# A change to a kernel

A Trainium2 kernel in Tile for eight cores. Each change is traced through the code before it is run; then its result is given, and at the end why.

## The inputs

From the reference program:

~~~python
kernel_name = 'mk_xattn_ffn_d1_seqx_r4_84ec20'
~~~

The reference program's inputs, by name, type and shape, before any split over the cores:

~~~text
x: bfloat16 [32, 112, 512]
ctx_2048: bfloat16 [32, 375, 512]
mask_BxSxS2_ff0: bfloat16 [32, 112, 375]
L0_xattn_wq: bfloat16 [512, 512]
L0_xattn_bq: bfloat16 [512]
L0_xattn_wk: bfloat16 [512, 512]
L0_xattn_bk: bfloat16 [512]
L0_xattn_wv: bfloat16 [512, 512]
L0_xattn_bv: bfloat16 [512]
L0_xattn_wo: bfloat16 [512, 512]
L0_xattn_bo: bfloat16 [512]
L0_ffn_gate_up_proj: bfloat16 [8, 704, 512]
L0_ffn_down_proj: bfloat16 [8, 512, 352]
L0_ffn_router_w: bfloat16 [8, 512]
~~~

## The kernel

This version passes the check below.

~~~python
import contextlib
import numpy as np
from concourse import mybir
import concourse.bass as bass
from concourse.masks import make_identity
from concourse.libnrt import logical_to_physical_core_id, get_dma_mask_from_physical, PhysicalAddress
BF = mybir.dt.bfloat16
F16 = mybir.dt.float16
F32 = mybir.dt.float32
I32 = mybir.dt.int32
AF = mybir.ActivationFunctionType
OP = mybir.AluOpType
AX = mybir.AxisListType
ET = mybir.EngineType
NB, N, C, L, H, D = 4, 112, 512, 375, 16, 32
E, HID = 8, 352
LP = 384
LC = [128, 128, 119]
MAGIC = 1536.0
ISD = float(np.float32(1.0 / np.sqrt(D)))
SHIFT = 36.0
SUM_LO, SUM_HI = 1e-26, 1e35
MASK_HI, MASK_LO, MASK_OFF = 4.0, -80.0, -1000.0
FORCE_SLOW = False
def input_shard_spec():
    A = ("core_a", "core_b", "hbm")
    return {"x": (A, None, None), "ctx_2048": (A, None, None), "mask_BxSxS2_ff0": (A, None, None)}
def kernel(tc, ins, outs):
    nc = tc.nc
    out = outs[0]
    x, ctx, mask = ins["x"], ins["ctx_2048"], ins["mask_BxSxS2_ff0"]
    W = {k: ins["L0_xattn_" + k] for k in ("wq", "wk", "wv", "wo", "bq", "bk", "bv", "bo")}
    gup, dp, rw = ins["L0_ffn_gate_up_proj"], ins["L0_ffn_down_proj"], ins["L0_ffn_router_w"]
    outr = out.rearrange("(r b) n c -> r b n c", b=NB)
    pieces = [(0, 2), (2, 3), (3, 4)]
    gath = [nc.dram_tensor(f"gath{b0}", [8, b1 - b0, N, C], BF) for b0, b1 in pieces]
    with contextlib.ExitStack() as st:
        cst = st.enter_context(tc.sbuf_pool(name="cst", bufs=1))
        psM = st.enter_context(tc.psum_pool(name="psM", bufs=2))
        psT = st.enter_context(tc.psum_pool(name="psT", bufs=2))
        sb = st.enter_context(tc.sbuf_pool(name="att", bufs=1))
        gT = cst.tile([128, E, 4, 2 * HID], BF, name="gT")
        dT = cst.tile([128, E, 3, C], BF, name="dT")
        x1 = cst.tile([N, NB, C], F32, name="x1")
        hT = cst.tile([128, 4, NB * N], BF, name="hT")
        cwT = cst.tile([E, NB * N], BF, name="cwT")
        identb = cst.tile([128, 128], BF, name="identb")
        identh = cst.tile([128, 128], F16, name="identh")
        identf = cst.tile([128, 128], F32, name="identf")
        onesf = cst.tile([128, 128], F32, name="onesf")
        sp = contextlib.ExitStack()
        pr = sp.enter_context(tc.sbuf_pool(name="prep", bufs=1))
        xn = sb.tile([N, NB, C], BF, name="xn")
        ofa = sb.tile([128, NB * C], F32, name="ofa")
        wo_n = ofa[:, :2 * C].bitcast(BF).rearrange("p (j c) -> p j c", j=4)
        wo_q = ofa[:, 2 * C:].bitcast(F16).rearrange("p (j c) -> p j c", j=4)
        wn = {"wq": pr.tile([128, 4, C], BF, name="n_wq"), "wo": wo_n}
        wT = {k: sb.tile([128, 4, C], BF, name="T_" + k) for k in ("wk", "wv", "wo")}
        wT["wq"] = pr.tile([128, 4, C], BF, name="T_wq")
        cTs = sb.tile([128, NB, 4, LP], BF, name="cT")
        cT = [cTs[:, b] for b in range(NB)]
        cO = [0, 0, 0, LP - L]
        ctxf = ctx.rearrange("b l c -> (b l) c")
        mk = sb.tile([N, NB, LP], BF, name="mk")
        pb = pr.tile([128, 2, 4], BF, name="pb")
        bvb = sb.tile([128, C], BF, name="bvb")
        bob = sb.tile([128, C], BF, name="bob")
        rwn = sb.tile([E, C], BF, name="rwn")
        nc.gpsimd.memset(mk[:, :, L:], 0.0)
        make_identity(nc, identb[:])
        nc.sync.dma_start(out=xn[:], in_=x.rearrange("b n c -> n b c"))
        nc.scalar.dma_start(out=wn["wq"][:], in_=W["wq"].rearrange("(j p) c -> p j c", p=128))
        def load_ctx(b):
            nc.sync.dma_start_transpose(out=cT[b], in_=ctxf[b * L - cO[b]:b * L - cO[b] + LP])
        nc.sync.dma_start_transpose(out=wT["wk"][:], in_=W["wk"][:, :])
        load_ctx(0)
        nc.sync.dma_start_transpose(out=wT["wv"][:], in_=W["wv"][:, :])
        load_ctx(1)
        nc.sync.dma_start(out=wn["wo"], in_=W["wo"].rearrange("(j p) c -> p j c", p=128))
        nc.sync.dma_start(out=mk[:, :, :L], in_=mask.rearrange("b n l -> n b l"))
        load_ctx(2)
        load_ctx(3)
        for e in range(E):
            nc.sync.dma_start_transpose(out=gT[:, e], in_=gup[e])
            nc.sync.dma_start_transpose(out=dT[:, e, 0:2], in_=dp[e, :, 0:256])
            nc.sync.dma_start_transpose(out=dT[:, e, 2:3], in_=dp[e, :, 224:352])
        nc.gpsimd.dma_start(out=pb[:, 0], in_=W["bq"].rearrange("(j p) -> p j", p=128))
        nc.gpsimd.dma_start(out=pb[:, 1], in_=W["bk"].rearrange("(j p) -> p j", p=128))
        nc.gpsimd.dma_start(out=rwn[:], in_=rw[:, :])
        nc.gpsimd.dma_start(out=bob[:], in_=W["bo"][:].partition_broadcast(128))
        nc.gpsimd.dma_start(out=bvb[:], in_=W["bv"][:].partition_broadcast(128))
        nc.vector.tensor_copy(out=identh[:], in_=identb[:])
        nc.vector.tensor_copy(out=identf[:], in_=identb[:])
        nc.gpsimd.memset(onesf[:], 1.0)
        consts = cst.tile([128, 4], F32, name="consts")
        nc.gpsimd.memset(consts[:, 0:1], -SHIFT)
        nc.gpsimd.memset(consts[:, 1:2], -MAGIC)
        nc.gpsimd.memset(consts[:, 2:3], float(np.e))
        nc.gpsimd.memset(consts[:, 3:4], MAGIC)
        mhalf = cst.tile([128, 4], F32, name="mhalf")
        nc.gpsimd.memset(mhalf[:], -0.5)
        okone = cst.tile([128, 1], BF, name="okone")
        nc.gpsimd.memset(okone[:], 1.0)
        iot = cst.tile([128, E], F32, name="iot")
        for e in range(E):
            nc.gpsimd.memset(iot[:, e:e + 1], float(e))
        kT = sb.tile([128, NB, 4, LP], BF, name="kT")
        V = sb.tile([128, 3, NB * H, D + 1], BF, name="V")
        qT = sb.tile([128, NB, 4, N], BF, name="qT")
        for b in range(NB):
            nc.gpsimd.memset(kT[:, b, :, L:], 0.0)
        for k in range(3):
            nc.gpsimd.memset(V[:, k, :, D:], 1.0)
        rsum = sb.tile([N, NB, H], F32, name="rsum")
        def quant_scales(pool, am, rows, ncol, tag):
            s = pool.tile([128, ncol], F32, name="s_" + tag)
            inv = pool.tile([128, ncol], F32, name="i_" + tag)
            nc.vector.tensor_scalar(out=s[:rows], in0=am, scalar1=1.0 / 127.0, scalar2=1e-8, op0=OP.mult, op1=OP.max)
            nc.vector.reciprocal(out=inv[:rows], in_=s[:rows])
            return s, inv
        T = dict(PE=0.0, ACT=0.0, DVE=0.0, POOL=0.0)
        R = {}
        taken = dict(mm=0, tr=0, S=0, gu=0)
        depth = dict(mm=2, tr=2, S=2, gu=3)
        streams = []
        HOP = 0.2
        def slot(kind):
            return f"{kind}.{taken[kind] % depth[kind]}"
        def take(kind):
            t = slot(kind)
            taken[kind] += 1
            R.pop(t, None)
            return t
        def use(eng, us, *made):
            T[eng] += us
            for t in made:
                R[t] = T[eng] + HOP
        def reset():
            top = max(T.values())
            for e in T:
                T[e] = top
            for kind in depth:
                for i in range(depth[kind]):
                    R[f"{kind}.{i}"] = 0.0
        def begins(want):
            eng, deps = want
            t = T[eng]
            for d in deps:
                d = d() if callable(d) else slot(d) if d in depth else d
                if d not in R:
                    return None
                t = max(t, R[d])
            return t
        def step(stream):
            eng, t = stream[1][0], begins(stream[1])
            T[eng] = t
            stream[1] = next(stream[2], None)
            if stream[1] is None:
                streams.remove(stream)
        def start(pri, task):
            want = next(task, None)
            if want is not None:
                streams.append([pri, want, task])
                streams.sort(key=lambda x: x[0])
        def run_all():
            while streams:
                able = [(begins(x[1]), x) for x in streams]
                able = [x for x in able if x[0] is not None]
                first = min(x[0] for x in able)
                step(next(x for t, x in able if t <= first + 0.25))
        def tick():
            again = True
            while again:
                again = False
                for x in list(streams):
                    t = begins(x[1])
                    if t is not None and t <= T["PE"] + 0.15:
                        step(x)
                        again = True
        def mm_tile():
            return psM.tile([128, C], F32, name="mm")
        def fold_max(src, rows, op1, op2, dst, tag):
            f1 = pr.tile([128, 4, 256], BF, name="f1")
            f2 = pr.tile([128, 4, 128], BF, name="f2")
            nc.vector.tensor_tensor(out=f1[:rows], in0=src[:rows, :, :256], in1=src[:rows, :, 256:], op=op1)
            nc.vector.tensor_tensor(out=f2[:rows], in0=f1[:rows, :, :128], in1=f1[:rows, :, 128:], op=op2)
            nc.vector.tensor_reduce(out=dst, in_=f2[:rows], axis=AX.X, op=op2)
        sw, inv_w, qh_w = {}, {}, {}
        def w_absmax(k):
            f = pr.tile([128, 4, C], BF, name="wf")
            nc.scalar.activation(out=f[:], in_=wn[k][:], func=AF.Abs)
            return f
        def w_scales(k, f):
            am = sb.tile([128, 4], F32, name="am_" + k)
            fold_max(f, 128, OP.max, OP.max, am[:], k)
            sw[k], inv_w[k] = quant_scales(sb, am[:], 128, 4, k)
        def w_quant(k, js, on_act=True):
            if k not in qh_w:
                qh_w[k] = pr.tile([128, 4, C], F16, name="qh")
            for j in js:
                if on_act:
                    nc.scalar.activation(out=qh_w[k][:, j], in_=wn[k][:, j], func=AF.Identity, bias=consts[:, 3:4], scale=inv_w[k][:, j:j + 1])
                else:
                    nc.vector.tensor_scalar(out=qh_w[k][:, j], in0=wn[k][:, j], scalar1=inv_w[k][:, j:j + 1], scalar2=MAGIC, op0=OP.mult, op1=OP.add)
        def w_transpose(k, ch):
            t = psT.tile([128, 2, C], F16, name="tr")
            for cj in range(2):
                for oj in range(4):
                    nc.tensor.transpose(t[:, cj, oj * 128:(oj + 1) * 128], qh_w[k][:, oj, (2 * ch + cj) * 128:(2 * ch + cj + 1) * 128], identh[:])
            nc.scalar.activation(out=wT[k][:, 2 * ch:2 * ch + 2], in_=t[:], func=AF.Identity, bias=consts[:, 1:2])
        def projK(b, o):
            p, t = mm_tile(), f"k{b}.{o}"
            free = take("mm")
            for k in range(4):
                nc.tensor.matmul(p[:, :L], lhsT=wT["wk"][:, k, o * 128:(o + 1) * 128], rhs=cT[b][:, k, cO[b]:cO[b] + L], start=(k == 0), stop=(k == 3))
            use("PE", 0.77, t)
            eng = "DVE" if b and T["DVE"] + 0.3 < T["ACT"] else "ACT"
            yield eng, [t]
            if eng == "DVE":
                nc.vector.tensor_scalar(out=kT[:, b, o, :L], in0=p[:, :L], scalar1=biasf[:, 1, o:o + 1], scalar2=None, op0=OP.add)
            else:
                nc.scalar.activation(out=kT[:, b, o, :L], in_=p[:, :L], func=AF.Identity, bias=biasf[:, 1, o:o + 1])
            use(eng, 0.5, free, f"K{b}.{o}")
        def projV(b, k):
            p, t = mm_tile(), f"v{b}.{k}"
            free = take("mm")
            for kk in range(4):
                nc.tensor.matmul(p[:LC[k]], lhsT=cT[b][:, kk, cO[b] + k * 128:cO[b] + k * 128 + LC[k]], rhs=wT["wv"][:, kk], start=(kk == 0), stop=(kk == 3))
            pv3 = p[:LC[k]].rearrange("p (h d) -> p h d", d=D)
            use("PE", 1.05, t)
            yield "DVE", [t]
            nc.vector.tensor_tensor(out=V[:LC[k], k, b * H:(b + 1) * H, :D], in0=pv3, in1=bvb[:LC[k]].rearrange("p (h d) -> p h d", d=D), op=OP.add)
            use("DVE", 0.6, free, f"V{b}.{k}")
        ms = contextlib.ExitStack()
        ms.enter_context(tc.manual_schedule(engines={ET.PE, ET.Activation, ET.DVE, ET.Pool, ET.SP}))
        biasf = sb.tile([128, 2, 4], F32, name="biasf")
        nc.gpsimd.tensor_scalar(out=biasf[:, 1], in0=pb[:, 1], scalar1=1.0, scalar2=None, op0=OP.mult)
        nc.gpsimd.tensor_scalar(out=biasf[:, 0], in0=pb[:, 0], scalar1=ISD, scalar2=None, op0=OP.mult)
        wf = w_absmax("wq")
        st6 = pr.tile([N, NB, 6], F32, name="st6")
        mv = sb.tile([N, NB, 2], F32, name="mv")
        for b in range(NB):
            nc.vector.bn_stats(out=st6[:, b], in_=xn[:, b])
        for b in range(NB):
            nc.vector.bn_aggr(out=mv[:, b], in_=st6[:, b])
        rstd = pr.tile([N, NB], F32, name="rstd")
        nc.vector.tensor_scalar(out=rstd[:], in0=mv[:, :, 1], scalar1=1e-5, scalar2=None, op0=OP.add)
        nc.gpsimd.tensor_tensor(out=rstd[:], in0=rstd[:], in1=mhalf[:N], op=OP.pow)
        w_scales("wq", wf)
        mx = pr.tile([N, 2, NB], F32, name="mx")
        fold_max(xn, N, OP.max, OP.max, mx[:, 0], "a")
        fold_max(xn, N, OP.min, OP.min, mx[:, 1], "b")
        a2 = pr.tile([N, 2, NB], F32, name="a2")
        nc.vector.tensor_tensor(out=a2[:, 0], in0=mx[:, 0], in1=mv[:, :, 0], op=OP.subtract)
        nc.vector.tensor_tensor(out=a2[:, 1], in0=mv[:, :, 0], in1=mx[:, 1], op=OP.subtract)
        aa = pr.tile([N, NB], F32, name="aa")
        nc.vector.tensor_tensor(out=aa[:], in0=a2[:, 0], in1=a2[:, 1], op=OP.max)
        nc.vector.tensor_tensor(out=aa[:], in0=aa[:], in1=rstd[:], op=OP.mult)
        sx, ivx = quant_scales(sb, aa[:], N, NB, "x")
        nc.vector.tensor_tensor(out=ivx[:N], in0=ivx[:N], in1=rstd[:], op=OP.mult)
        qb = pr.tile([N, NB], F32, name="qb")
        nc.vector.tensor_tensor(out=qb[:], in0=ivx[:N], in1=mv[:, :, 0], op=OP.mult)
        nc.vector.tensor_scalar(out=qb[:], in0=qb[:], scalar1=-1.0, scalar2=MAGIC, op0=OP.mult, op1=OP.add)
        qx = pr.tile([N, NB, C], F16, name="qx")
        for b in range(NB):
            nc.vector.tensor_scalar(out=qx[:, b], in0=xn[:, b], scalar1=ivx[:N, b:b + 1], scalar2=qb[:, b:b + 1], op0=OP.mult, op1=OP.add)
        dg = pr.tile([N, NB, N], F32, name="dg")
        for b in range(NB):
            nc.gpsimd.tensor_scalar(out=dg[:, b], in0=identf[:N, :N], scalar1=sx[:N, b:b + 1], scalar2=ISD, op0=OP.mult, op1=OP.mult)
        w_quant("wq", (0, 1))
        list(projK(0, 0))
        list(projK(0, 1))
        w_quant("wq", (2, 3))
        list(projK(0, 2))
        list(projK(0, 3))
        w_transpose("wq", 0)
        w_transpose("wq", 1)
        xT = pr.tile([128, 4, NB * N], BF, name="xT")
        for half in range(2):
            t = psT.tile([128, 2, C], F16, name="tr")
            for jj in range(2):
                for b in range(NB):
                    nc.tensor.transpose(t[:, jj, b * N:(b + 1) * N], qx[:, b, (2 * half + jj) * 128:(2 * half + jj + 1) * 128], identh[:N, :N])
            if half == 0:
                nc.vector.tensor_scalar(out=xT[:, 0:2], in0=t[:, :, :NB * N], scalar1=-MAGIC, scalar2=None, op0=OP.add)
            else:
                nc.scalar.activation(out=xT[:, 2:4], in_=t[:, :, :NB * N], func=AF.Identity, bias=consts[:, 1:2])
        sxp = mm_tile()
        nc.tensor.matmul(sxp[:, :NB * N], lhsT=onesf[:N], rhs=dg[:].rearrange("p b n -> p (b n)"), start=True, stop=True)
        sxb = pr.tile([128, NB * N], F32, name="sxb")
        nc.vector.tensor_copy(out=sxb[:], in_=sxp[:, :NB * N])
        for o in range(4):
            p = mm_tile()
            for k in range(4):
                nc.tensor.matmul(p[:, :NB * N], lhsT=wT["wq"][:, k, o * 128:(o + 1) * 128], rhs=xT[:, k], start=(k == 0), stop=(k == 3))
            qf = pr.tile([128, NB * N], F32, name="qf", bufs=2)
            nc.vector.scalar_tensor_tensor(out=qf[:], in0=p[:, :NB * N], scalar=sw["wq"][:, o:o + 1], in1=sxb[:], op0=OP.mult, op1=OP.mult)
            nc.scalar.activation(out=qT[:, :, o], in_=qf[:].rearrange("p (b n) -> p b n", n=N), func=AF.Identity, bias=biasf[:, 0, o:o + 1])
        rwT = sb.tile([128, 4, E], BF, name="rwT")
        rwp = psT.tile([128, 2, C], BF, name="tr")
        for j in range(4):
            nc.tensor.transpose(rwp[:, 0, j * E:(j + 1) * E], rwn[:, j * 128:(j + 1) * 128], identb[:E, :E])
        nc.vector.tensor_copy(out=rwT[:], in_=rwp[:, 0, :4 * E].rearrange("p (j e) -> p j e", e=E))
        sp.close()
        wk3 = st.enter_context(tc.sbuf_pool(name="wk3", bufs=2, reuse_waits="tile"))
        swo = sb.tile([128, C], F32, name="swo")
        def prep_wo():
            am = sb.tile([128, 4], F32, name="am_wo")
            yield "DVE", ["wo"]
            for j in range(4):
                nc.vector.tensor_reduce(out=am[:, j:j + 1], in_=wn["wo"][:, j], axis=AX.X, op=OP.max, apply_absolute_value=True)
                use("DVE", 0.6)
                yield "DVE", []
            s, inv = quant_scales(sb, am[:], 128, 4, "wo")
            use("DVE", 0.5)
            for j in range(4):
                nc.vector.tensor_scalar(out=wo_q[:, j], in0=wn["wo"][:, j], scalar1=inv[:, j:j + 1], scalar2=MAGIC, op0=OP.mult, op1=OP.add)
            use("DVE", 0.9, "wo_q")
            dgo = wk3.tile([128, C], F32, name="yf", bufs=1)
            yield "POOL", ["wo_q"]
            for j in range(4):
                nc.gpsimd.tensor_scalar(out=dgo[:, j * 128:(j + 1) * 128], in0=identf[:], scalar1=s[:, j:j + 1], scalar2=None, op0=OP.mult)
            use("POOL", 2.3, "dgo")
            for ch in range(2):
                yield "PE", ["wo_q", "tr"]
                free = take("tr")
                t = psT.tile([128, 2, C], F16, name="tr")
                for cj in range(2):
                    for oj in range(4):
                        nc.tensor.transpose(t[:, cj, oj * 128:(oj + 1) * 128], wo_q[:, oj, (2 * ch + cj) * 128:(2 * ch + cj + 1) * 128], identh[:])
                use("PE", 0.5, "wo_t")
                yield "ACT", ["wo_t"]
                nc.scalar.activation(out=wT["wo"][:, 2 * ch:2 * ch + 2], in_=t[:], func=AF.Identity, bias=consts[:, 1:2])
                use("ACT", 0.95, free)
            yield "PE", ["mm", "dgo"]
            free = take("mm")
            swp = mm_tile()
            nc.tensor.matmul(swp[:], lhsT=onesf[:], rhs=dgo[:], start=True, stop=True)
            use("PE", 1.05, "swp")
            yield "ACT", ["swp"]
            nc.scalar.copy(out=swo[:], in_=swp[:])
            use("ACT", 0.53, free, "wo_done")
            for b in range(NB):
                yield "POOL", []
                nc.gpsimd.tensor_tensor(out=x1[:, b], in0=xn[:, b], in1=bob[:N], op=OP.add)
                use("POOL", 1.1, f"xb{b}")
        def small(n, cols, dt=F32):
            return wk3.tile([N, cols], dt, name=n)
        def post(b, slow=False):
            q = "s" if slow else b
            yield "DVE", [f"of{q}.0", f"of{q}.1"]
            of = ofa[:N, bass.ds(b * C, C)]
            x1b = x1[:, bass.ds(b, 1), :].rearrange("p o c -> p (o c)")
            am = small("am", 1)
            nc.vector.tensor_reduce(out=am[:], in_=of, axis=AX.X, op=OP.max, apply_absolute_value=True)
            use("DVE", 0.6)
            yield "DVE", []
            so, ivo = quant_scales(wk3, am[:], N, 1, "o")
            qo = wk3.tile([N, C], F16, name="qo")
            nc.vector.tensor_scalar(out=qo[:], in0=of, scalar1=ivo[:N], scalar2=MAGIC, op0=OP.mult, op1=OP.add)
            use("DVE", 0.85, f"qo{q}")
            yield "PE", [f"qo{q}", "tr"]
            free = take("tr")
            t = psT.tile([128, 2, C], F16, name="tr")
            for j in range(4):
                nc.tensor.transpose(t[:, 0, j * N:(j + 1) * N], qo[:, j * 128:(j + 1) * 128], identh[:N, :N])
            use("PE", 0.25, f"ot{q}")
            eng = "DVE" if slow or T["DVE"] <= T["ACT"] else "ACT"
            yield eng, [f"ot{q}"]
            oT = wk3.tile([128, 4, N], BF, name="oT")
            if eng == "DVE":
                nc.vector.tensor_scalar(out=oT[:], in0=t[:, 0, :4 * N].rearrange("p (j n) -> p j n", n=N), scalar1=-MAGIC, scalar2=None, op0=OP.add)
            else:
                nc.scalar.activation(out=oT[:], in_=t[:, 0, :4 * N].rearrange("p (j n) -> p j n", n=N), func=AF.Identity, bias=consts[:, 1:2])
            use(eng, 0.4, free, f"oT{q}")
            yield "PE", [f"oT{q}", "mm", "wo_done"]
            free = take("mm")
            y = mm_tile()
            for j in range(4):
                nc.tensor.matmul(y[:N], lhsT=oT[:, j], rhs=wT["wo"][:, j], start=(j == 0), stop=(j == 3))
            use("PE", 1.05, f"y{q}")
            yield "DVE", [f"y{q}", f"xb{q}"]
            yf = wk3.tile([128, C], F32, name="yf", bufs=1)
            nc.vector.scalar_tensor_tensor(out=yf[:N], in0=y[:N], scalar=so[:N], in1=swo[:N], op0=OP.mult, op1=OP.mult)
            use("DVE", 0.66, free)
            if slow:
                nc.vector.tensor_tensor(out=x1b, in0=xn[:, bass.ds(b, 1), :].rearrange("p o c -> p (o c)"), in1=bob[:N], op=OP.add)
            nc.vector.tensor_tensor(out=x1b, in0=yf[:N], in1=x1b, op=OP.add)
            use("DVE", 0.7)
            yield "DVE", []
            s6, m2, r2 = small("s6", 6), small("m2", 2), small("r2", 1)
            nc.vector.bn_stats(out=s6[:], in_=x1b)
            nc.vector.bn_aggr(out=m2[:], in_=s6[:])
            nc.vector.tensor_scalar(out=r2[:], in0=m2[:, 1:2], scalar1=1e-5, scalar2=None, op0=OP.add)
            nc.gpsimd.tensor_tensor(out=r2[:], in0=r2[:], in1=mhalf[:N, :1], op=OP.pow)
            use("DVE", 1.1)
            T["POOL"] = max(T["POOL"], T["DVE"] + HOP)
            use("POOL", 0.5, f"r{q}")
            yield "DVE", [f"r{q}"]
            hb = wk3.tile([N, C], BF, name="hb")
            nc.vector.tensor_scalar(out=hb[:], in0=x1b, scalar1=m2[:, 0:1], scalar2=r2[:], op0=OP.subtract, op1=OP.mult)
            use("DVE", 0.46, f"hb{q}")
            yield "PE", [f"hb{q}", "tr"]
            free = take("tr")
            t = psT.tile([128, 2, C], BF, name="tr")
            for j in range(4):
                nc.tensor.transpose(t[:, 0, j * N:(j + 1) * N], hb[:, j * 128:(j + 1) * 128], identb[:N, :N])
            use("PE", 0.25, f"ht{q}")
            yield "ACT", [f"ht{q}"]
            nc.scalar.copy(out=hT[:, :, bass.ds(b * N, N)], in_=t[:, 0, :4 * N].rearrange("p (j n) -> p j n", n=N))
            use("ACT", 0.42, free, f"hT{q}")
            yield "PE", [f"hT{q}", "mm"]
            free = take("mm")
            lg = mm_tile()
            for j in range(4):
                nc.tensor.matmul(lg[:N, :E], lhsT=hT[:, j, bass.ds(b * N, N)], rhs=rwT[:, j], start=(j == 0), stop=(j == 3))
            use("PE", 0.1, f"lg{q}")
            yield "DVE", [f"lg{q}"]
            lgs, m8, i8 = small("lgs", E), small("m8", 8), small("i8", 8, mybir.dt.uint32)
            nc.vector.tensor_copy(out=lgs[:], in_=lg[:N, :E])
            nc.vector.max(out=m8[:], in_=lgs[:])
            nc.vector.max_index(out=i8[:], in_max=m8[:], in_values=lgs[:])
            i2, df, ex, w1 = small("i2", 2), small("df", 1), small("ex", 1), small("w1", 2)
            nc.vector.tensor_tensor(out=df[:], in0=m8[:, 1:2], in1=m8[:, 0:1], op=OP.subtract)
            nc.gpsimd.tensor_tensor(out=ex[:], in0=consts[:N, 2:3], in1=df[:], op=OP.pow)
            use("DVE", 0.9, free)
            T["POOL"] = max(T["POOL"], T["DVE"] + HOP)
            use("POOL", 0.5, f"ex{q}")
            yield "DVE", [f"ex{q}"]
            nc.vector.tensor_copy(out=i2[:], in_=i8[:, 0:2])
            nc.vector.tensor_scalar(out=w1[:, 0:1], in0=ex[:], scalar1=1.0, scalar2=None, op0=OP.add)
            nc.vector.reciprocal(out=w1[:, 0:1], in_=w1[:, 0:1])
            nc.vector.tensor_tensor(out=w1[:, 1:2], in0=w1[:, 0:1], in1=ex[:], op=OP.mult)
            c1, c2, cw = small("c1", E), small("c2", E), small("cw", E, BF)
            nc.vector.tensor_scalar(out=c1[:], in0=iot[:N], scalar1=i2[:, 0:1], scalar2=w1[:, 0:1], op0=OP.is_equal, op1=OP.mult)
            nc.vector.tensor_scalar(out=c2[:], in0=iot[:N], scalar1=i2[:, 1:2], scalar2=w1[:, 1:2], op0=OP.is_equal, op1=OP.mult)
            nc.vector.tensor_tensor(out=cw[:], in0=c1[:], in1=c2[:], op=OP.add)
            use("DVE", 1.4, f"cw{q}")
            yield "PE", [f"cw{q}", "tr"]
            free = take("tr")
            t = psT.tile([128, 2, C], BF, name="tr")
            nc.tensor.transpose(t[:E, 0, :N], cw[:], identb[:N, :N])
            use("PE", 0.06, f"ct{q}")
            yield "ACT", [f"ct{q}"]
            nc.scalar.copy(out=cwT[:, bass.ds(b * N, N)], in_=t[:E, 0, :N])
            use("ACT", 0.15, free, f"cwT{q}")
        def normalise(O, nh, sums, dst):
            rc = wk3.tile([N, 8], F32, name="rc")
            nc.vector.tensor_copy(out=sums, in_=O[:N, :, D])
            nc.vector.reciprocal(out=rc[:, :nh], in_=sums)
            nc.vector.tensor_tensor(out=dst.rearrange("p (h d) -> p h d", d=D), in0=O[:N, :, :D], in1=rc[:, :nh].unsqueeze(2).to_broadcast([N, nh, D]), op=OP.mult)
        def slow_attn(b, sl):
            with tc.For_i(0, 4) as g:
                qs = sl.tile([128, N], BF, name="qs")
                nc.vector.tensor_copy(out=qs[:], in_=qT[:, bass.ds(b, 1), bass.ds(g, 1), :])
                ks = sl.tile([128, LP], BF, name="ks")
                nc.vector.tensor_copy(out=ks[:], in_=kT[:, bass.ds(b, 1), bass.ds(g, 1), :])
                for j in range(4):
                    S = mm_tile()
                    nc.tensor.matmul(S[:N, :L], lhsT=qs[32 * j:32 * j + 32, :], rhs=ks[32 * j:32 * j + 32, :L], start=True, stop=True, tile_position=(32 * j, 0))
                    sm = sl.tile([N, L], F32, name="sm")
                    nc.vector.tensor_tensor(out=sm[:], in0=S[:N, :L], in1=mk[:, bass.ds(b, 1), :L], op=OP.add)
                    nm = small("nm", 1)
                    nc.vector.tensor_reduce(out=nm[:], in_=sm[:], axis=AX.X, op=OP.max)
                    nc.vector.tensor_scalar(out=nm[:], in0=nm[:], scalar1=-1.0, scalar2=None, op0=OP.mult)
                    pn = sl.tile([N, L], BF, name="pn")
                    nc.scalar.activation(out=pn[:], in_=sm[:], func=AF.Exp, bias=nm[:])
                    t = psT.tile([128, 2, C], BF, name="tr")
                    for k in range(3):
                        nc.tensor.transpose(t[:LC[k], 0, k * N:(k + 1) * N], pn[:, k * 128:k * 128 + LC[k]], identb[:N, :N])
                    pT = sl.tile([128, 3, N], BF, name="pT")
                    for k in range(3):
                        nc.vector.tensor_copy(out=pT[:LC[k], k], in_=t[:LC[k], 0, k * N:(k + 1) * N])
                    O = mm_tile()
                    for k in range(3):
                        nc.tensor.matmul(O[:N, :D + 1], lhsT=pT[:LC[k], k], rhs=V[:LC[k], k, bass.ds(b * H + g * 4 + j, 1), :], start=(k == 0), stop=(k == 2))
                    rs = small("rs", 1)
                    normalise(O[:, :D + 1].rearrange("p (h d) -> p h d", d=D + 1), 1, rs[:], ofa[:N, bass.ds(b * C + (g * 4 + j) * D, D)])
        fb = st.enter_context(tc.sbuf_pool(name="ffn", bufs=2, reuse_waits="tile"))
        HO = [0, 128, 224]
        CH = 3 * E
        NP = CH // 2
        at = [fb.tile([128, CH, 128], BF, name="at0", bufs=1)[:], cTs[:, 2:4].rearrange("p b j l -> p (b j l)").rearrange("p (c n) -> p c n", n=128)]
        okv = at[0].rearrange("p c n -> p (c n)")
        okm = okv[:N, :NB * LP].rearrange("p (b l) -> p b l", b=NB)
        okt = okv[:N, NB * LP:(NB + 2) * LP].rearrange("p (b l) -> p b l", b=2)
        outt = wT["wk"][:N]
        cbs, Ys, hs = {}, {}, {}
        def weights(b, e):
            yield "PE", [f"cwT{b}", "mm"]
            free = take("mm")
            cp = mm_tile()
            for i in range(4):
                nc.tensor.matmul(cp[:, i * N:(i + 1) * N], lhsT=identb[:E, e + i:e + i + 1].to_broadcast([E, 128]), rhs=cwT[:, b * N:b * N + N], start=True, stop=True)
            use("PE", 0.23, f"cp{b}.{e}")
            yield "ACT", [f"cp{b}.{e}"]
            cb = fb.tile([128, 4 * N], BF, name="cb", bufs=4)
            nc.scalar.copy(out=cb[:], in_=cp[:, :4 * N])
            use("ACT", 0.43, free, f"cb{b}.{e}")
            for i in range(4):
                yield "DVE", [f"cb{b}.{e}"] + ([f"used{b - 1}.{e + i - 2}"] if b and e + i > 1 else [])
                h = fb.tile([128, 4, N], BF, name="hs", bufs=10)
                nc.vector.tensor_tensor(out=h[:], in0=hT[:, :, b * N:b * N + N], in1=cb[:, i * N:(i + 1) * N].unsqueeze(1).to_broadcast([128, 4, N]), op=OP.mult)
                hs[b, e + i] = h
                use("DVE", 0.3, f"hs{b}.{e + i}")
        last_exp = []
        late_psum = []
        def gu_kind():
            return slot("gu" if late_psum else "mm")
        def gate_up(b, i):
            es = sorted({2 * i // 3, (2 * i + 1) // 3})
            yield "PE", [gu_kind, f"hT{b}"] + [f"hs{b}.{e}" for e in es]
            if late_psum:
                free = take("gu")
                gu = late_psum[0].tile([128, 4 * 128], F32, name="gu", bufs=3)
            else:
                free = take("mm")
                gu = mm_tile()
            gu = gu[:].rearrange("p (s n) -> p s n", s=4)
            for s in range(4):
                e, j = divmod(2 * i + s % 2, 3)
                o = s // 2 * HID + HO[j]
                for k in range(4):
                    rhs = hs[b, e][:, k] if s > 1 else hT[:, k, b * N:b * N + N]
                    nc.tensor.matmul(gu[:, s, :N], lhsT=gT[:, e, k, o:o + 128], rhs=rhs, start=(k == 0), stop=(k == 3))
                use("PE", 0.23, f"gu{b}.{i}.{s}")
                if s == 1:
                    yield "PE", []
            for c in (2 * i, 2 * i + 1):
                if c % 3 == 2:
                    R[f"used{b}.{c // 3}"] = T["PE"]
            start(0, act(b, i, gu, free))
        def act(b, i, gu, free):
            yield "ACT", [f"gu{b}.{i}.1"]
            sg = fb.tile([128, 2, N], BF, name="sg", bufs=4)
            a = at[b % 2][:, 2 * i:2 * i + 2, :N]
            th = None
            if last_exp:
                nc.scalar.activation(out=sg[:], in_=gu[:, 0:2, :N], func=AF.Silu)
            else:
                th = fb.tile([128, 2, N], F32, name="th", bufs=1)
                nc.scalar.activation(out=th[:], in_=gu[:, 0:2, :N], func=AF.Tanh, scale=0.5)
            use("ACT", 0.27, f"sg{b}.{i}")
            if th is not None:
                T["DVE"] = max(T["DVE"], T["ACT"] + HOP)
                nc.vector.scalar_tensor_tensor(out=sg[:], in0=th[:], scalar=1.0, in1=gu[:, 0:2, :N], op0=OP.add, op1=OP.mult)
                use("DVE", 0.35)
            yield "DVE", [f"sg{b}.{i}", f"gu{b}.{i}.3"]
            if th is not None:
                nc.vector.scalar_tensor_tensor(out=a, in0=sg[:], scalar=0.5, in1=gu[:, 2:4, :N], op0=OP.mult, op1=OP.mult)
            else:
                nc.vector.tensor_tensor(out=a, in0=gu[:, 2:4, :N], in1=sg[:], op=OP.mult)
            use("DVE", 0.3, free, f"at{b}.{i}")
        def slow_gate_up(e, sl):
            sel = small("sel", E, BF)
            nc.vector.tensor_scalar(out=sel[:E, 0:1], in0=identb[:E, bass.ds(e, 1)], scalar1=1.0, scalar2=None, op0=OP.mult)
            cp = mm_tile()
            nc.tensor.matmul(cp[:, :N], lhsT=sel[:E, 0:1].to_broadcast([E, 128]), rhs=cwT[:, :N], start=True, stop=True)
            cb = sl.tile([128, N], BF, name="scb")
            nc.scalar.copy(out=cb[:], in_=cp[:, :N])
            hse = sl.tile([128, 4, N], BF, name="shs")
            nc.vector.tensor_tensor(out=hse[:], in0=hT[:, :, :N], in1=cb[:].unsqueeze(1).to_broadcast([128, 4, N]), op=OP.mult)
            for j in range(3):
                gu = mm_tile()
                for s in range(2):
                    for k in range(4):
                        nc.tensor.matmul(gu[:, s * 256:s * 256 + N], lhsT=gT[:, bass.ds(e, 1), k, s * HID + HO[j]:s * HID + HO[j] + 128], rhs=hse[:, k] if s else hT[:, k, :N], start=(k == 0), stop=(k == 3))
                sg = sl.tile([128, N], BF, name="ssg")
                nc.scalar.activation(out=sg[:], in_=gu[:, :N], func=AF.Silu)
                nc.vector.tensor_tensor(out=at[0][:, bass.ds(e * 3 + j, 1), :N], in0=gu[:, 256:256 + N], in1=sg[:], op=OP.mult)
        def down(b, c):
            e, i = divmod(c, 3)
            if c == 0:
                Ys[b] = late_psum[0].tile([128, C], F32, name="Y", bufs=1)
            nc.tensor.matmul(Ys[b][:], lhsT=at[b % 2][:, c], rhs=dT[:, e, i], start=(c == 0), stop=(c == CH - 1))
            use("PE", 0.26)
            if c == CH - 1:
                nc.vector.tensor_tensor(out=outt[:, b], in0=Ys[b][:N], in1=x1[:, b], op=OP.add)
        def gather(p):
            b0, b1 = pieces[p]
            mine = outt[:, b0:b1]
            nc.scalar.dma_start(out=out[b0:b1].rearrange("b n c -> n b c"), in_=mine)
            with tc.collective(replica_groups=[list(range(8))], shared_outs=[gath[p][:]], sems=1, stream=f"piece{p}") as cc:
                (recv,) = cc.sems
                for arm in tc.SwitchCoreId([ET.Pool, ET.SP], n=256):
                    rank = arm.logical % 8
                    base = arm.logical - rank
                    par = arm.node_id_4 & 1
                    phys = [logical_to_physical_core_id(base % 128 + r, par, trn_type="TRN2") for r in range(8)]
                    masks = [get_dma_mask_from_physical(phys[r], phys[0]) for r in range(8)]
                    if rank:
                        pa = PhysicalAddress.from_phys(phys[0])
                        cc.remote_dma(gath[p][rank].rearrange("b n c -> n b c"), mine, remote_sem=recv, pid=pa.pnc, routing_id=pa.rid, dma_engine_mask=masks[rank])
                    else:
                        cc.wait_entry_barrier(synchronizes=[gath[p][:]])
                        cc.wait_inc(recv, sum(bin(m).count("1") for m in masks[1:]), acquire=[gath[p][:]])
                        nc.sync.dma_start(out=outr[1:8, b0:b1], in_=gath[p][1:8])
        def mask_ok():
            for half in range(2):
                h2 = slice(2 * half, 2 * half + 2)
                yield "DVE", ["mk"]
                nc.vector.tensor_scalar(out=okm[:, h2], in0=mk[:, h2], scalar1=MASK_LO, scalar2=None, op0=OP.is_ge)
                use("DVE", 0.27)
                yield "DVE", []
                nc.vector.tensor_scalar(out=okt, in0=mk[:, h2], scalar1=MASK_OFF, scalar2=None, op0=OP.is_le)
                use("DVE", 0.27)
                yield "DVE", []
                nc.vector.tensor_tensor(out=okm[:, h2], in0=okm[:, h2], in1=okt, op=OP.add)
                use("DVE", 0.47)
                yield "DVE", []
                nc.vector.tensor_scalar(out=okt, in0=mk[:, h2], scalar1=MASK_HI, scalar2=None, op0=OP.is_le)
                use("DVE", 0.27)
                yield "DVE", []
                nc.vector.tensor_tensor(out=okm[:, h2], in0=okm[:, h2], in1=okt, op=OP.mult)
                use("DVE", 0.47, "okm")
            yield "PE", ["okm", "mm"]
            free = take("mm")
            p = mm_tile()
            for b in range(NB):
                nc.tensor.matmul(p[:1, :LP], lhsT=okone[:N], rhs=okm[:, b], start=(b == 0), stop=(b == NB - 1))
            use("PE", 0.8, "okp")
            yield "DVE", ["okp"]
            nc.vector.tensor_reduce(out=tmk[:], in_=p[:1, :LP], axis=AX.X, op=OP.add)
            use("DVE", 0.46, free)
            yield "POOL", ["okp"]
            nc.gpsimd.memset(at[0][:, :, N:], 0.0)
            use("POOL", 0.4, "at0")
        flags = sb.tile([1, 1], I32, name="flags")
        tmk = sb.tile([1, 1], F32, name="tmk")
        def check():
            yield "DVE", [f"of{b}.{h}" for b in range(NB) for h in range(2)]
            ok = wk3.tile([N, 2, NB, H], F32, name="ok", bufs=1)
            nc.vector.tensor_scalar(out=ok[:, 0], in0=rsum[:], scalar1=SUM_LO, scalar2=None, op0=OP.is_ge)
            nc.vector.tensor_scalar(out=ok[:, 1], in0=rsum[:], scalar1=SUM_HI, scalar2=None, op0=OP.is_le)
            use("DVE", 0.3, "ok")
            yield "PE", ["ok", "mm"]
            free = take("mm")
            p = mm_tile()
            nc.tensor.matmul(p[:1, :2 * NB * H], lhsT=onesf[:N, :1], rhs=ok[:].rearrange("p a b h -> p (a b h)"), start=True, stop=True)
            use("PE", 0.3, "okq")
            yield "DVE", ["okq"]
            tot = wk3.tile([1, 1], F32, name="tot", bufs=1)
            nc.vector.tensor_reduce(out=tot[:], in_=p[:1, :2 * NB * H], axis=AX.X, op=OP.add)
            good = float(N * NB * (LP + 2 * H))
            nc.vector.tensor_scalar(out=flags[:], in0=tot[:], scalar1=tmk[:], scalar2=good + (1.0 if FORCE_SLOW else 0.0), op0=OP.add, op1=OP.is_lt)
            use("DVE", 0.6, free)
        spP = contextlib.ExitStack()
        pp = spP.enter_context(tc.sbuf_pool(name="pp", bufs=1, reuse_waits="tile"))
        spS = contextlib.ExitStack()
        psS = spS.enter_context(tc.psum_pool(name="psS", bufs=2))
        Pt = [pp.tile([128, 3, H * N + 16], BF, name=f"P{i}") for i in range(2)]
        for i in range(2):
            nc.gpsimd.memset(Pt[i][:, :, H * N:], 0.0)
        ets, Ss = {}, {}
        def exp_mask(b, mt, free):
            yield "ACT", [f"mt{b}"]
            ets[b] = pp.tile([128, 3, N], BF, name="et", bufs=2)
            nc.scalar.activation(out=ets[b][:], in_=mt[:, 0, :3 * N].rearrange("p (k n) -> p k n", n=N), func=AF.Exp)
            use("ACT", 0.34, free, f"et{b}")
        def scores():
            for b in range(NB):
                yield "PE", ["tr", "mk"] + ([f"mul{b - 2}.{k}" for k in range(3)] if b > 1 else [])
                free = take("tr")
                mt = psT.tile([128, 2, C], BF, name="tr")
                for k in range(3):
                    nc.tensor.transpose(mt[:, 0, k * N:(k + 1) * N], mk[:, b, k * 128:(k + 1) * 128], identb[:N, :N])
                use("PE", 0.17, f"mt{b}")
                start(0, exp_mask(b, mt, free))
                for k in range(3):
                    for jh in range(2):
                        yield "PE", ["S"] + [f"K{b}.{o}" for o in range(4)]
                        free = take("S")
                        S = psS.tile([128, 2, C], F32, name="S")
                        for g in range(4):
                            for j in (2 * jh, 2 * jh + 1):
                                nc.tensor.matmul(S[:, j % 2, g * N:(g + 1) * N], lhsT=kT[32 * j:32 * j + 32, b, g, k * 128:(k + 1) * 128],
                                                 rhs=qT[32 * j:32 * j + 32, b, g], start=True, stop=True, tile_position=(32 * j, 0))
                        Ss[b, k, jh] = S, free
                        use("PE", 0.3, f"S{b}.{k}.{jh}")
        def exps():
            for b in range(NB):
                for k in range(3):
                    for jh in range(2):
                        yield "ACT", [f"S{b}.{k}.{jh}"] + ([f"pv{b - 2}.0", f"pv{b - 2}.1"] if b > 1 else [])
                        S, free = Ss[b, k, jh]
                        Pv = Pt[b % 2][:, k, :H * N].rearrange("p (g j n) -> p j g n", j=4, n=N)
                        nc.scalar.activation(out=Pv[:, 2 * jh:2 * jh + 2], in_=S[:, :, :4 * N].rearrange("p j (g n) -> p j g n", n=N), func=AF.Exp, bias=consts[:, 0:1])
                        use("ACT", 0.89, free, f"P{b}.{k}.{jh}")
            last_exp.append(True)
            spS.close()
            late_psum.append(st.enter_context(tc.psum_pool(name="psF", bufs=2)))
        def mask_mult(ks, eng, step, us):
            for b in range(NB):
                for k in ks:
                    for h in range(0, H, step):
                        yield eng, [f"P{b}.{k}.0", f"P{b}.{k}.1", f"et{b}"]
                        pk = Pt[b % 2][:LC[k], k, h * N:(h + step) * N].rearrange("p (h n) -> p h n", n=N)
                        (nc.gpsimd if eng == "POOL" else nc.vector).tensor_tensor(out=pk, in0=pk, in1=ets[b][:LC[k], k:k + 1, :].to_broadcast([LC[k], step, N]), op=OP.mult)
                        use(eng, us, *([f"mul{b}.{k}"] if h + step == H else []))
        def norm(b, hh, O, free):
            yield "DVE", [f"pv{b}.{hh}"]
            normalise(O[:, :8 * (D + 1)].rearrange("p (h d) -> p h d", d=D + 1), 8, rsum[:, b, hh * 8:hh * 8 + 8], ofa[:N, b * C + hh * 256:b * C + (hh + 1) * 256])
            use("DVE", 0.75, free, f"of{b}.{hh}")
        def pv():
            for b in range(NB):
                P = Pt[b % 2]
                for hh in range(2):
                    yield "PE", ["mm"] + [f"mul{b}.{k}" for k in range(3)] + [f"V{b}.{k}" for k in range(3)] + ["wo_done"]
                    free = take("mm")
                    O = mm_tile()
                    for h8 in range(8):
                        h = hh * 8 + h8
                        for k in range(3):
                            nc.tensor.matmul(O[:, h8 * (D + 1):(h8 + 1) * (D + 1)], lhsT=P[:LC[k], k, h * N:h * N + 128], rhs=V[:LC[k], k, b * H + h], start=(k == 0), stop=(k == 2))
                    use("PE", 0.66, f"pv{b}.{hh}")
                    start(0, norm(b, hh, O, free))
        def project():
            for v in range(NB):
                for f, b, i in [(projV, v, i) for i in range(3)] + [(projK, v + 1, i) for i in range(4) if v + 1 < NB]:
                    yield "PE", ["mm", f"c{b}", "wv"]
                    start(0, f(b, i))
        def pairs():
            for i in range(NP):
                yield from gate_up(0, i)
        def clear_dT():
            for e in range(E):
                yield "POOL", ["dT"]
                nc.gpsimd.memset(dT[0:32, e, 2], 0.0)
                use("POOL", 0.46)
        def then(*tasks):
            for t in tasks:
                yield from t
        reset()
        base = T["PE"]
        for t, at_us in dict(wo=3.0, mk=0.0, wv=1.5, c0=0.0, c1=1.0, c2=6.0, c3=8.0, dT=40.0).items():
            R[t] = base + at_us
        start(1, exps())
        start(2, scores())
        start(3, mask_mult((0,), "POOL", 4, 1.0))
        start(3, mask_mult((1, 2), "DVE", H, 1.0))
        start(3, pv())
        start(4, then(post(0), weights(0, 0), weights(0, 4)))
        start(5, post(1))
        start(6, prep_wo())
        start(7, mask_ok())
        start(8, project())
        start(9, check())
        start(9, clear_dT())
        start(10, pairs())
        run_all()
        behind = nc.gpsimd.memset(cst.tile([1, 1], F32, name="mark")[:], 0.0)
        ms.close()
        for p in range(len(pieces)):
            tc.hold_ready_signals([list(range(8))], behind.ins, stream=f"piece{p}")
        ms.enter_context(tc.manual_schedule(engines={ET.PE, ET.Activation, ET.DVE, ET.Pool, ET.SP}))
        spP.close()
        flag = nc.values_load(flags[:], engines=[ET.PE, ET.Activation, ET.DVE, ET.Pool, ET.SP], min_val=0, max_val=1)
        with tc.If(flag > 0):
            with tc.sbuf_pool(name="slow", bufs=2) as sl:
                with tc.For_i(0, NB) as bi:
                    slow_attn(bi, sl)
                with tc.For_i(0, 2) as bi:
                    for _ in post(bi, slow=True):
                        pass
                with tc.For_i(0, E) as ei:
                    slow_gate_up(ei, sl)
        nc.gpsimd.memset(at[1][:, :, N:], 0.0)
        reset()
        start(0, then(weights(1, 0), weights(1, 4)))
        todo = [(0, 0, c) for c in range(CH)]
        for t in range(NB * NP - NP + 2):
            b, i = divmod(t + NP, NP)
            if i == 0 and b + 1 < NB:
                start(5, then(post(b + 1), weights(b + 1, 0), weights(b + 1, 4)))
            if t == 0:
                for _ in range(8):
                    down(*todo.pop(0)[1:])
                    tick()
            if b < NB:
                for want in gate_up(b, i):
                    while begins(want) is None:
                        step(next(x for x in streams if begins(x[1]) is not None))
                    T["PE"] = begins(want)
                    tick()
                todo += [(t, b, 2 * i), (t, b, 2 * i + 1)]
            for _ in range(4 if len(todo) > 6 else 2):
                if not todo or (todo[0][1] and t - todo[0][0] < 1):
                    break
                tick()
                _, bd, cd = todo.pop(0)
                down(bd, cd)
                if cd == CH - 1:
                    if bd == 0:
                        ms.close()
                        ms.enter_context(tc.manual_schedule(engines={ET.PE, ET.Activation, ET.DVE}))
                    for p in range(len(pieces)):
                        if pieces[p][1] == bd + 1:
                            gather(p)
                    break
            tick()
        assert not todo and not streams
        ms.close()
~~~

## The check

Each version is built for the chip and then run in the instruction-level simulator with its race detector on. The run must end, and the outputs must be finite and agree with the reference within bounds. A version can fail by a data race, a semaphore race, a deadlock, NaN or inf, wrong values, a read of memory that it has not written, or a refusal by the build. The simulator fills memory that was never written with NaN and refuses most reads of bytes that still belong to an earlier tile. Tile gives a tile its slot at its first write; tiles of one tag take their slots in the order in which the code first writes them, while other ready work may be reordered; a deadlock over slots is found when the kernel is built.

## Change 1, to the kernel above

~~~diff
--- before.py
+++ after.py
@@ -228,9 +228,14 @@
                 nc.tensor.matmul(p[:LC[k]], lhsT=cT[b][:, kk, cO[b] + k * 128:cO[b] + k * 128 + LC[k]], rhs=wT["wv"][:, kk], start=(kk == 0), stop=(kk == 3))
             pv3 = p[:LC[k]].rearrange("p (h d) -> p h d", d=D)
             use("PE", 1.05, t)
-            yield "DVE", [t]
-            nc.vector.tensor_tensor(out=V[:LC[k], k, b * H:(b + 1) * H, :D], in0=pv3, in1=bvb[:LC[k]].rearrange("p (h d) -> p h d", d=D), op=OP.add)
-            use("DVE", 0.6, free, f"V{b}.{k}")
+            eng = "DVE" if T["DVE"] < T["ACT"] else "ACT"
+            yield eng, [t]
+            Vo = V[:LC[k], k, b * H:(b + 1) * H, :D]
+            if eng == "DVE":
+                nc.vector.tensor_copy(out=Vo, in_=pv3)
+            else:
+                nc.scalar.copy(out=Vo, in_=pv3)
+            use(eng, 0.57, free, f"V{b}.{k}")
         ms = contextlib.ExitStack()
         ms.enter_context(tc.manual_schedule(engines={ET.PE, ET.Activation, ET.DVE, ET.Pool, ET.SP}))
         biasf = sb.tile([128, 2, 4], F32, name="biasf")
@@ -476,6 +481,8 @@
                         nc.tensor.matmul(O[:N, :D + 1], lhsT=pT[:LC[k], k], rhs=V[:LC[k], k, bass.ds(b * H + g * 4 + j, 1), :], start=(k == 0), stop=(k == 2))
                     rs = small("rs", 1)
                     normalise(O[:, :D + 1].rearrange("p (h d) -> p h d", d=D + 1), 1, rs[:], ofa[:N, bass.ds(b * C + (g * 4 + j) * D, D)])
+                    o = ofa[:N, bass.ds(b * C + (g * 4 + j) * D, D)]
+                    nc.vector.tensor_tensor(out=o, in0=o, in1=bvb[:N, bass.ds((g * 4 + j) * D, D)], op=OP.add)
         fb = st.enter_context(tc.sbuf_pool(name="ffn", bufs=2, reuse_waits="tile"))
         HO = [0, 128, 224]
         CH = 3 * E
@@ -700,12 +707,16 @@
         def norm(b, hh, O, free):
             yield "DVE", [f"pv{b}.{hh}"]
             normalise(O[:, :8 * (D + 1)].rearrange("p (h d) -> p h d", d=D + 1), 8, rsum[:, b, hh * 8:hh * 8 + 8], ofa[:N, b * C + hh * 256:b * C + (hh + 1) * 256])
-            use("DVE", 0.75, free, f"of{b}.{hh}")
+            use("DVE", 0.75, free, f"on{b}.{hh}")
+            yield "POOL", [f"on{b}.{hh}"]
+            o = ofa[:N, b * C + hh * 256:b * C + (hh + 1) * 256]
+            nc.gpsimd.tensor_tensor(out=o, in0=o, in1=bvb[:N, hh * 256:(hh + 1) * 256], op=OP.add)
+            use("POOL", 0.57, f"of{b}.{hh}")
         def pv():
             for b in range(NB):
                 P = Pt[b % 2]
                 for hh in range(2):
-                    yield "PE", ["mm"] + [f"mul{b}.{k}" for k in range(3)] + [f"V{b}.{k}" for k in range(3)] + ["wo_done"]
+                    yield "PE", ["mm"] + [f"mul{b}.{k}" for k in range(3)] + [f"V{b}.{k}" for k in range(3)] + ["wo_q" if b < 2 else "wo_done"]
                     free = take("mm")
                     O = mm_tile()
                     for h8 in range(8):
@@ -732,19 +743,19 @@
                 yield from t
         reset()
         base = T["PE"]
-        for t, at_us in dict(wo=3.0, mk=0.0, wv=1.5, c0=0.0, c1=1.0, c2=6.0, c3=8.0, dT=40.0).items():
+        for t, at_us in dict(wo=0.0, mk=0.0, wv=1.5, c0=0.0, c1=1.0, c2=6.0, c3=8.0, dT=40.0).items():
             R[t] = base + at_us
-        start(1, exps())
+        start(10, exps())
         start(2, scores())
         start(3, mask_mult((0,), "POOL", 4, 1.0))
-        start(3, mask_mult((1, 2), "DVE", H, 1.0))
-        start(3, pv())
-        start(4, then(post(0), weights(0, 0), weights(0, 4)))
-        start(5, post(1))
-        start(6, prep_wo())
-        start(7, mask_ok())
-        start(8, project())
-        start(9, check())
+        start(1, mask_mult((1, 2), "DVE", H, 1.0))
+        start(1, pv())
+        start(3, then(post(0), weights(0, 0), weights(0, 4)))
+        start(6, post(1))
+        start(3, prep_wo())
+        start(9, mask_ok())
+        start(4, project())
+        start(7, check())
         start(9, clear_dT())
         start(10, pairs())
         run_all()
~~~

### Trace

1. The hunks, in order.
 - `projV`: the bias add leaves the PSUM evacuation. It becomes a copy of `pv3` into `V` on DVE or ACT, with `free` and `V{b}.{k}` published by that engine.
 - `slow_attn`: a VectorE add of `bvb` onto the 32 columns of `ofa` just normalised.
 - `norm`: DVE publishes `on{b}.{hh}`. A new POOL step adds `bvb` to 256 columns of `ofa` and publishes `of{b}.{hh}`.
 - `pv`: batches 0 and 1 wait for `wo_q` instead of `wo_done`.
 - Start list: `wo` is modelled at 0.0, and the priorities of `exps`, `mask_mult` on DVE, `pv`, both `post`s, `prep_wo`, `mask_ok`, `project` and `check` change.
 No tile, tag or pool is added, so space does not change.

2. `projV` operands. `Vo = V[:LC[k], k, b * H:(b + 1) * H, :D]` is [128 or 119, 16, 32] in bf16 SBUF. `pv3` is [same rows, 16, 32] in fp32 PSUM. ScalarE and VectorE may both read PSUM. For k=2 both sides have 119 rows. The ones column `V[:, k, :, D:]` is separate and is not touched. `eng` is chosen before the yield and used after it, so the engine waited on is the one that issues. The bank goes back through `use(eng, 0.57, free, ...)` in both branches.

3. Is the bias still counted exactly once? The fast path computes (sum P·V)/(sum P), with the sums from column D. A constant bv added to every row of V contributes exactly bv after the division, so adding it afterwards is equivalent. Head h occupies columns h·32 to h·32+31. `hh * 256` in `bvb` matches `b * C + hh * 256` in `ofa`. For hh=1 the range is 256:512, the last 8 heads. `rsum` reads only column D and is unaffected. V is now rounded without the bias, and the bias joins in fp32, which loses no accuracy.

4. The slow path reads the same bias-free `V`, so it needs the add too. `o = ofa[:N, bass.ds(b * C + (g * 4 + j) * D, D)]` names the bytes that `normalise` wrote one line earlier. `bvb[:N, bass.ds((g * 4 + j) * D, D)]` ends at column 512 for g=3, j=3. Each head is overwritten by `normalise` first and then gets one add, so a bias left by the fast path is not doubled. Both inputs start at partition 0, so the different-quadrant hazard does not arise. This closes.

5. The POOL add. `nc.gpsimd.tensor_tensor(out=o, in0=o, in1=bvb[:N, ...])` has all operands in SBUF. The Trainium skill says GpSimd cannot access PSUM, and nothing here is in PSUM. `bvb` is filled by `nc.gpsimd.dma_start(out=bvb[:], ...)` before the manual schedule begins. The fp32 output written in place covers the same partitions on the same elements. The write by DVE, the add by POOL and the `tensor_reduce` in `post` touch one tile in emission order, and Tile places the semaphores. Does any reader go around the add? `post(0)` waits for `of0.0` and `of0.1`, which only POOL now publishes, and `check` waits for all eight. `post(2)` and `post(3)` start after `run_all` has drained every stream.

6. `pv` with `wo_q`: what lies under the `ofa` columns it frees? `wo_n = ofa[:, :2 * C].bitcast(BF)` covers fp32 columns 0:1024, which are batches 0 and 1. `wo_q = ofa[:, 2 * C:]` covers 1024:2048, which are batches 2 and 3. `norm` for b=0 writes 0:512 and for b=1 writes 512:1024, so only `wo_n` is overwritten. The last reads of `wo_n` are the four `tensor_scalar(out=wo_q[:, j], in0=wn["wo"][:, j], ...)`, emitted just before `use("DVE", 0.9, "wo_q")`. Thus `pv0` cannot be emitted until those reads are. For b=2 the first write is at column 1024, where the PE transposes still read `wo_q`. That case keeps `wo_done`, published after the transposes. The split at 2 is exact.

7. Does anything else depend on `pv0` having waited for `wo_done`? `wT["wo"]` and `swo` are used from the `y` step of `post` on, and that step waits for `wo_done` itself. The tag `yf` has bufs=1 and is shared by `dgo` and `post`'s `yf`. `dgo` is written at the POOL step and read by the `swp` matmul before `wo_done`, while `post`'s `yf` comes after `y`, so the order holds. `post` may now hold a `tr` slot while `prep_wo` wants one, but its next step evacuates that slot and needs only `ot{q}`. No cycle results.

8. Can the list scheduler run dry, so that `min` meets an empty list? `prep_wo` needs `wo`, present from the start, then `tr` and `mm`. Every holder of `mm` (`projK`, `projV`, `pv`/`norm`, `gate_up`/`act`, `check`, `mask_ok`, `weights`, `post`, `prep_wo`) frees it in a step that requires no further `mm`. `exps` for b=2 needs `pv0.*`, which needs `wo_q` and no later exponent. For b=3 it needs `pv1.*`, likewise. `pv2` needs `wo_done`, which needs only `prep_wo`. Priority breaks ties among steps within 0.25 of the earliest, so priority 10 delays `exps` but does not block it.

9. Since `wo` is modelled earlier, could DVE really wait for the DMA in a cycle? The load of `wn["wo"]` is on the SP queue and was issued before this schedule. DVE may stall, but the load depends on none of this later work.

10. Two orders rest on priority alone. `check` (7) now outranks `mask_ok` (9), yet it reads `tmk`. `check` waits for `of3.1`, which needs 24 exponents of 0.89, or 21 µs of ACT, besides pv and norm. `mask_ok` needs about 3.5 µs of DVE plus four matmuls and a reduce.

11. The second: `okm` and `okt` live in `at[0]`, and `act(0, i)` writes `at[0]` without waiting for `mask_ok`. `act(0, 0)` needs `hT0`, which needs the six b=0 exponents (5.3), POOL's four multiplies (4.0) beside `dgo` and the `x1` adds, two pv/norm rounds, and most of `post(0)` with its PE and POOL round trips. Before that point DVE has about 3.8 of `prep_wo`, 2 of multiplies, some copies, 1.5 of norms and several microseconds of `post`, with gaps in between. `first = min(...)` selects the earliest start, so a DVE that lags ACT or POOL takes `mask_ok`, which is ready at `mk=0.0`. By these modelled costs `mask_ok` ends first. A full simulation of the list is not done here, so a small doubt remains.

12. Moving the end of `exps` moves the change from `mm` to `gu`. `spS.close()` follows the emission of the last S read. psM 2 + psT 2 + psS 4 is 8 banks, and psF (3 `gu` + 1 `Y`) reuses the four of psS. `gu_kind` is evaluated at selection and `late_psum` is tested in that same step. `act` computes the same value by Tanh or Silu.

13. Weighing: the riskiest new access is the write of `ofa` batches 0 and 1 over `wo_n`. It is closed by `use("DVE", 0.9, "wo_q")` after the last read and by the 2C split. The remaining doubt is the priority-only order of `mask_ok` against `act` in `at[0]`, where the modelled times leave room. No fault was found, so the forecast is a pass.

Verdict before the run: it passes the check (chance of passing: 86 in 100).

### Result

The version read memory that it had not written, or went out of bounds.

~~~text
concourse.bass_interp.WorkerFailure: Worker process crashed during simulation: 1 (exit code 1), 2 (exit code 1), 3 (exit code 1), 4 (exit code 1), 5 (exit code 1), 6 (exit code 1), 7 (exit code 1), 8 (exit code 1)
Worker 1 raised RuntimeError: Attempt to read data for sbuf tensor tmk_395 (id: 69) accessed memory that's uninitialized
(The other workers' errors are in this exception's `raised`, and on stderr.)
~~~

## Why change 1 failed

Another version passed the same check. Against the failing version:

~~~diff
--- before.py
+++ after.py
@@ -628,7 +628,7 @@
             use("PE", 0.8, "okp")
             yield "DVE", ["okp"]
             nc.vector.tensor_reduce(out=tmk[:], in_=p[:1, :LP], axis=AX.X, op=OP.add)
-            use("DVE", 0.46, free)
+            use("DVE", 0.46, free, "tmk")
             yield "POOL", ["okp"]
             nc.gpsimd.memset(at[0][:, :, N:], 0.0)
             use("POOL", 0.4, "at0")
@@ -645,7 +645,7 @@
             p = mm_tile()
             nc.tensor.matmul(p[:1, :2 * NB * H], lhsT=onesf[:N, :1], rhs=ok[:].rearrange("p a b h -> p (a b h)"), start=True, stop=True)
             use("PE", 0.3, "okq")
-            yield "DVE", ["okq"]
+            yield "DVE", ["okq", "tmk"]
             tot = wk3.tile([1, 1], F32, name="tot", bufs=1)
             nc.vector.tensor_reduce(out=tot[:], in_=p[:1, :2 * NB * H], axis=AX.X, op=OP.add)
             good = float(N * NB * (LP + 2 * H))
~~~

The message names `tmk`, read while uninitialized. Its only writer is in `mask_ok`: `nc.vector.tensor_reduce(out=tmk[:], in_=p[:1, :LP], ...)`. Its only reader is in `check`: `nc.vector.tensor_scalar(out=flags[:], in0=tot[:], scalar1=tmk[:], ...)`. In the failing version `check` waits only for the eight `of` tokens, then `ok`, `mm` and `okq`; none of them stands for `tmk`. The write published only `free`.

Both are generators, so emission order follows the modelled times and the priorities. Change 1 gave `check` 7 and `mask_ok` 9, and moved other DVE work ahead. The message shows that `check` reached its last step while `mask_ok` still had steps left: the read was emitted before the write, since Tile would have made the read wait for a write emitted earlier. All of this is inside the manual schedule; a dependency can only run from a write traced earlier, so none held the read back.

The repair publishes `"tmk"` and adds it to the wait, `yield "DVE", ["okq", "tmk"]`. `begins` returns None until the token exists, so the write is always emitted first. That is a cure.

A chip would be harmed: by the code, `flags` decides `tc.If(flag > 0)`, and a leftover value in `tmk` could skip the slow path when it is needed, or run it for nothing. Not run on a chip.

The trace in hindsight. Step 10 went wrong. It saw that `check` "reads `tmk`" and that the order rested "on priority alone", then closed it with a partial time sum: 24 exponents of 0.89 (21.36) against "about 3.5 µs of DVE" for `mask_ok`. It assumed that DVE would have a free gap early enough. The sum of `mask_ok`'s first ten DVE steps is right (3.5), but `run_all` takes the first stream in priority order within 0.25 of the earliest start, and each of those ten steps, and the reduce after them, must win against DVE streams that nearly all stand above 9. The missing token was printed: `use("DVE", 0.46, free)` after the write and `yield "DVE", ["okq"]` before the read.

Step 11's claim that "`mask_ok` ends first", before `act` writes `at[0]`, leans on the same estimate; the failure undermines it, and no message tests it. The passing version adds no token there. Step 13 did not even name `tmk` among the remaining doubts. In the kernel before change 1, `mask_ok` at 7 stood above `check` at 9; only that order and the modelled times protected `tmk`.

To carry over. When a change reorders priorities in a list scheduler that emits the instructions, check for every tile passed between two tasks that the reader waits for a token published after the write; an estimate of modelled times does not close a missing token.
